# A change to a kernel

A Trainium2 kernel in Tile. Each change is traced through the code before it is run; then its result is given, and at the end why.

## The inputs

The reference program's inputs, by name, type and shape:

~~~text
L0_attn_a_x: float32 [8, 512, 256]
L0_attn_a_W_q: float32 [256, 256]
L0_attn_a_W_k: float32 [256, 256]
L0_attn_a_W_v: float32 [256, 256]
L0_attn_b_q_w: float32 [16, 64, 256]
L0_attn_b_q_b: float32 [16, 1, 64]
L0_attn_b_k_w: float32 [16, 64, 256]
L0_attn_b_k_b: float32 [16, 1, 64]
L0_attn_b_v_w: float32 [16, 64, 256]
L0_attn_b_v_b: float32 [16, 1, 64]
L0_attn_b_l_w: float32 [256, 1024]
L0_attn_b_l_b: float32 [1, 256]
L0_ffn_W_r: float32 [256, 256]
L0_ffn_W_k: float32 [256, 256]
L0_ffn_W_v: float32 [256, 256]
L0_ffn_mu_r: float32 [256]
L0_ffn_mu_k: float32 [256]
~~~

## The kernel

This version passes the check below.

~~~python
from contextlib import ExitStack
import concourse.bass as bass
import concourse.tile as tile
from concourse import mybir
from concourse._compat import with_exitstack
from concourse.masks import make_identity
F32 = mybir.dt.float32
AF = mybir.ActivationFunctionType
ALU = mybir.AluOpType
AX = mybir.AxisListType
P = 128
B, S, D = 8, 512, 256
H, HD = 16, 64
NT = S // P
KC = D // P
NP = H // 2
LN_EPS = 1e-5
NORM_EPS = 1e-12
@with_exitstack
def kernel_body(ctx: ExitStack, tc: tile.TileContext, a: dict, out: bass.AP):
    nc = tc.nc
    const = ctx.enter_context(tc.tile_pool(name="const", bufs=1))
    res = ctx.enter_context(tc.tile_pool(name="res", bufs=4))
    one = ctx.enter_context(tc.tile_pool(name="one", bufs=1))
    two = ctx.enter_context(tc.tile_pool(name="two", bufs=2))
    small = ctx.enter_context(tc.tile_pool(name="small", bufs=4))
    vpool = ctx.enter_context(tc.tile_pool(name="vpool", bufs=3))
    epool = ctx.enter_context(tc.tile_pool(name="epool", bufs=6))
    cpool = ctx.enter_context(tc.tile_pool(name="cpool", bufs=9))
    ps_sc = ctx.enter_context(tc.tile_pool(name="ps_sc", bufs=2, space=bass.MemoryType.PSUM))
    ps_cx = ctx.enter_context(tc.tile_pool(name="ps_cx", bufs=1, space=bass.MemoryType.PSUM))
    ps_mm = ctx.enter_context(tc.tile_pool(name="ps_mm", bufs=3, space=bass.MemoryType.PSUM))
    x = {}
    def load_x(b):
        x[b] = res.tile([P, NT, D], F32, tag="x", name=f"x_{b}")
        nc.sync.dma_start(out=x[b], in_=a["x"][b].rearrange("(t p) d -> p t d", p=P))
    def weight(name, shape, queue):
        t = const.tile(shape, F32, tag=name, name=name)
        queue.dma_start(out=t, in_=a[name])
        return t
    load_x(0)
    wkv = weight("wkv", [P, KC, 2 * D], nc.scalar)
    wq = weight("wq", [P, KC, D], nc.sync)
    mu = weight("mu", [P, 2, KC], nc.gpsimd)
    fr = weight("fr", [P, KC, D], nc.scalar)
    fk = weight("fk", [P, KC, D], nc.sync)
    fv = weight("fv", [P, KC, D], nc.scalar)
    qb = weight("qb", [P, NP], nc.gpsimd)
    kb = weight("kb", [P, NP], nc.gpsimd)
    vb = const.tile([P, H * HD], F32, tag="vb", name="vb")
    nc.gpsimd.dma_start(out=vb, in_=a["vb"].partition_broadcast(P))
    lb = const.tile([P, 1, D], F32, tag="lb", name="lb")
    nc.gpsimd.dma_start(out=lb[:, 0, :], in_=a["lb"].partition_broadcast(P))
    av = weight("av", [P, KC, H * HD], nc.sync)
    ak = weight("ak", [P, KC, H * HD], nc.scalar)
    aq = weight("aq", [P, KC, H * HD], nc.sync)
    load_x(1)
    al = weight("al", [P, NP, D], nc.scalar)
    ident = const.tile([P, P], F32, tag="ident", name="ident")
    make_identity(nc, ident)
    mean_s = const.tile([P, P], F32, tag="mean_s", name="mean_s")
    nc.gpsimd.memset(mean_s, 1.0 / S)
    neg_half = const.tile([P, 2 * NT], F32, tag="neg_half", name="neg_half")
    nc.gpsimd.memset(neg_half, -0.5)
    qb8 = const.tile([P, NP], F32, tag="qb8", name="qb8")
    nc.vector.tensor_scalar(qb8, qb, HD**-0.5, None, ALU.mult)
    def bank(name):
        return ps_mm.tile([P, 512], F32, tag="mm", name=name)
    def normed_t(src, name, dst, at):
        mv = small.tile([P, NT, 2], F32, tag="mv", name=f"mv_{name}")
        for t in range(NT):
            st = small.tile([P, 6], F32, tag="st", name=f"st_{name}_{t}")
            nc.vector.bn_stats(st, src[:, t, :])
            nc.vector.bn_aggr(mv[:, t, :], st)
        rstd = small.tile([P, NT], F32, tag="rstd", name=f"rstd_{name}")
        nc.gpsimd.tensor_scalar(rstd, mv[:, :, 1], LN_EPS, 1.0, ALU.add, ALU.mult)
        nc.gpsimd.tensor_tensor(rstd, rstd, neg_half[:, :NT], ALU.pow)
        yield
        xn = one.tile([P, NT, D], F32, tag="xn", name=f"xn_{name}")
        for t in range(NT):
            nc.vector.tensor_scalar(
                xn[:, t, :], src[:, t, :], mv[:, t, 0:1], rstd[:, t : t + 1],
                ALU.subtract, ALU.mult,
            )
        yield
        for kc in range(KC):
            ps = bank(f"tr_{name}_{kc}")
            for t in range(NT):
                nc.tensor.transpose(
                    ps[:, t * P : (t + 1) * P], xn[:, t, kc * P : (kc + 1) * P], ident
                )
            if kc % 2 == 0:
                nc.scalar.copy(dst[:, kc, at : at + S], ps)
            else:
                nc.vector.tensor_copy(dst[:, kc, at : at + S], ps)
        yield
    def rows(name, lhs, rhs, tp):
        ps = bank(name)
        for u in range(2):
            t = 2 * tp + u
            n = len(lhs)
            for i in range(n):
                nc.tensor.matmul(
                    ps[:, u * D : (u + 1) * D],
                    lhsT=lhs[i][:, t * P : (t + 1) * P],
                    rhs=rhs[:, i, :],
                    start=(i == 0),
                    stop=(i == n - 1),
                )
        return ps
    def ffn(xb, name):
        xp = one.tile([P, KC, S + 1], F32, tag="xp", name=f"xp_{name}")
        nc.gpsimd.memset(xp[:, :, 0:1], 0.0)
        yield from normed_t(xb, name, xp, 1)
        xr = one.tile([P, KC, S], F32, tag="xr", name=f"xr_{name}")
        xk = one.tile([P, KC, S], F32, tag="xk", name=f"xk_{name}")
        nc.gpsimd.tensor_tensor(xr, xp[:, :, 1 : S + 1], xp[:, :, 0:S], ALU.subtract)
        for i, dst in ((1, xk), (0, xr)):
            for kc in range(KC):
                nc.vector.scalar_tensor_tensor(
                    dst[:, kc, :], xr[:, kc, :], mu[:, i, kc : kc + 1], xp[:, kc, 0:S],
                    ALU.mult, ALU.add,
                )
        yield
        r = two.tile([P, NT, D], F32, tag="er", name=f"r_{name}")
        for tp in range(NT // 2):
            ps = rows(f"r_{name}_{tp}", [xr[:, kc, :] for kc in range(KC)], fr, tp)
            rt = r[:, 2 * tp : 2 * tp + 2, :].rearrange("p t d -> p (t d)")
            nc.scalar.activation(rt, ps, AF.Exp, scale=-1.0)
            nc.gpsimd.tensor_scalar(rt, rt, 1.0, 1.0, ALU.add, ALU.mult)
            nc.vector.reciprocal(rt, rt)
            yield
        ka = two.tile([P, KC, S], F32, tag="ka", name=f"ka_{name}")
        for dc in range(KC):
            ps = bank(f"k_{name}_{dc}")
            for kc in range(KC):
                nc.tensor.matmul(
                    ps, lhsT=fk[:, kc, dc * P : (dc + 1) * P], rhs=xk[:, kc, :],
                    start=(kc == 0), stop=(kc == KC - 1),
                )
            rl = two.tile([P, S], F32, tag="rl", name=f"rl_{name}_{dc}")
            nc.scalar.activation(rl, ps, AF.Relu)
            nc.vector.tensor_mul(ka[:, dc, :], ps, rl)
            yield
        for tp in range(NT // 2):
            ps = rows(f"o_{name}_{tp}", [ka[:, kc, :] for kc in range(KC)], fv, tp)
            rt = r[:, 2 * tp : 2 * tp + 2, :].rearrange("p t d -> p (t d)")
            xt = xb[:, 2 * tp : 2 * tp + 2, :].rearrange("p t d -> p (t d)")
            nc.vector.tensor_mul(rt, ps, rt)
            nc.gpsimd.tensor_tensor(xt, xt, rt, ALU.add)
            yield
    xta, vh = {}, {}
    def front(b):
        xb = x[b]
        xt = two.tile([P, KC, S], F32, tag="xt", name=f"xt_{b}")
        yield from normed_t(xb, f"a{b}", xt, 0)
        ss = small.tile([P, 2, NT], F32, tag="ss", name=f"ss_{b}")
        kv = two.tile([P, NT, D], F32, tag="ka", name=f"kv_{b}")
        qs = two.tile([P, NT, D], F32, tag="er", name=f"qs_{b}")
        for t in range(NT):
            ps = bank(f"kv_{b}_{t}")
            for kc in range(KC):
                nc.tensor.matmul(
                    ps, lhsT=xt[:, kc, t * P : (t + 1) * P], rhs=wkv[:, kc, :],
                    start=(kc == 0), stop=(kc == KC - 1),
                )
            vs = two.tile([P, D], F32, tag="av", name=f"av_{b}_{t}")
            nc.scalar.copy(vs, ps[:, D:])
            sq = two.tile([P, D], F32, tag="sq", name=f"sqk_{b}_{t}")
            nc.scalar.activation(sq, ps[:, :D], AF.Square, accum_out=ss[:, 0, t : t + 1])
            nc.vector.tensor_mul(kv[:, t, :], ps[:, :D], vs)
            yield
        for tp in range(NT // 2):
            ps = rows(f"q_{b}_{tp}", [xt[:, kc, :] for kc in range(KC)], wq, tp)
            for u in range(2):
                t = 2 * tp + u
                sq = two.tile([P, D], F32, tag="sq", name=f"sqq_{b}_{t}")
                nc.scalar.activation(
                    sq, ps[:, u * D : (u + 1) * D], AF.Square, accum_out=ss[:, 1, t : t + 1]
                )
            nc.scalar.copy(qs[:, 2 * tp : 2 * tp + 2, :].rearrange("p t d -> p (t d)"), ps)
            yield
        rn = small.tile([P, 2, NT], F32, tag="rn", name=f"rn_{b}")
        nc.gpsimd.tensor_scalar(rn, ss, NORM_EPS**2, 1.0, ALU.max, ALU.mult)
        rnf = rn.rearrange("p a t -> p (a t)")
        nc.gpsimd.tensor_tensor(rnf, rnf, neg_half, ALU.pow)
        yield
        ps = bank(f"gf_{b}")
        for t in range(NT):
            mk = two.tile([P, P], F32, tag="mk", name=f"mk_{b}_{t}")
            nc.vector.tensor_scalar(mk, mean_s, rn[:, 0, t : t + 1], None, ALU.mult)
            nc.tensor.matmul(
                ps[:, :D], lhsT=mk, rhs=kv[:, t, :], start=(t == 0), stop=(t == NT - 1)
            )
        gf = two.tile([P, D], F32, tag="gf", name=f"gf_{b}")
        nc.scalar.copy(gf, ps[:, :D])
        yield
        for t in range(NT):
            nc.vector.scalar_tensor_tensor(
                qs[:, t, :], qs[:, t, :], rn[:, 1, t : t + 1], gf, ALU.mult, ALU.mult
            )
        nc.gpsimd.tensor_tensor(xb, xb, qs, ALU.add)
        yield
        yield from ffn(xb, f"f{b}")
        xta[b] = two.tile([P, KC, S], F32, tag="xt", name=f"xta_{b}")
        yield from normed_t(xb, f"n{b}", xta[b], 0)
        nc.gpsimd.tensor_tensor(xb, xb, lb.to_broadcast([P, NT, D]), ALU.add)
        for half in range(2):
            v = vpool.tile([P, NT, 512], F32, tag="v", name=f"v_{b}_{half}")
            vh[b, half] = v
            cols = slice(half * 512, half * 512 + 512)
            for t in range(NT):
                ps = bank(f"v_{b}_{half}_{t}")
                for kc in range(KC):
                    nc.tensor.matmul(
                        ps, lhsT=xta[b][:, kc, t * P : (t + 1) * P], rhs=av[:, kc, cols],
                        start=(kc == 0), stop=(kc == KC - 1),
                    )
                nc.vector.tensor_tensor(v[:, t, :], ps, vb[:, cols], ALU.add)
                if t % 2:
                    yield
    ctxt = {}
    def tail(b):
        xb = x[b]
        for tp in range(NT // 2):
            ps = rows(f"y_{b}_{tp}", [ctxt[b, p] for p in range(NP)], al, tp)
            xt = xb[:, 2 * tp : 2 * tp + 2, :].rearrange("p t d -> p (t d)")
            nc.vector.tensor_tensor(xt, ps, xt, ALU.add)
            yield
        yield from ffn(xb, f"g{b}")
        nc.sync.dma_start(out=out[b].rearrange("(t p) d -> p t d", p=P), in_=xb)
    qk, es, sums, vsc, cps = {}, {}, {}, {}, {}
    def project(g):
        b, p = divmod(g, NP)
        cols = slice(p * P, (p + 1) * P)
        kt = two.tile([P, S], F32, tag="kt", name=f"kt_{g}")
        qt = two.tile([P, S], F32, tag="qt", name=f"qt_{g}")
        for w, dst in ((ak, kt), (aq, qt)):
            ps = bank(f"qk_{g}")
            for kc in range(KC):
                nc.tensor.matmul(
                    ps, lhsT=w[:, kc, cols], rhs=xta[b][:, kc, :],
                    start=(kc == 0), stop=(kc == KC - 1),
                )
            if dst is kt:
                nc.vector.tensor_scalar(kt, ps, kb[:, p : p + 1], None, ALU.add)
            else:
                nc.scalar.activation(
                    qt, ps, AF.Identity, bias=qb8[:, p : p + 1], scale=HD**-0.5
                )
            yield
        qk[g] = (kt, qt)
    def scores(g, c):
        kt, qt = qk[g]
        if c == 0:
            sums[g] = small.tile([P, NT, 2], F32, tag="sums", name=f"sums_{g}")
        ps = ps_sc.tile([P, 2, S], F32, tag="sc", name=f"sc_{g}_{c}")
        for j in range(2):
            hs = slice(j * HD, (j + 1) * HD)
            nc.tensor.matmul(
                ps[:, j, :], lhsT=kt[hs, c * P : (c + 1) * P], rhs=qt[hs, :],
                start=True, stop=True,
            )
        nm = small.tile([P, 2], F32, tag="nm", name=f"nm_{g}_{c}")
        nc.vector.tensor_reduce(nm, ps, AX.X, ALU.max, negate=True)
        e = epool.tile([P, 2, S], F32, tag="e", name=f"e_{g}_{c}")
        for j in range(2):
            nc.scalar.activation(
                e[:, j, :], ps[:, j, :], AF.Exp, bias=nm[:, j : j + 1],
                accum_out=sums[g][:, c, j : j + 1],
            )
        es[g, c] = e
    def scale_v(g):
        b, p = divmod(g, NP)
        rs = small.tile([P, NT, 2], F32, tag="rs", name=f"rs_{g}")
        nc.vector.reciprocal(rs, sums[g])
        vs = two.tile([P, NT, 2, HD], F32, tag="vs", name=f"vs_{g}")
        cols = slice((p % 4) * P, (p % 4 + 1) * P)
        nc.gpsimd.tensor_tensor(
            vs,
            vh[b, p // 4][:, :, cols].rearrange("p t (j d) -> p t j d", j=2),
            rs.unsqueeze(3).to_broadcast([P, NT, 2, HD]),
            ALU.mult,
        )
        vsc[g] = vs
    def context(g, c):
        if c == 0:
            cps[g] = ps_cx.tile([P, S], F32, tag="cx", name=f"cx_{g}")
        for j in range(2):
            nc.tensor.matmul(
                cps[g][j * HD : (j + 1) * HD, :], lhsT=vsc[g][:, c, j, :],
                rhs=es[g, c][:, j, :], start=(c == 0), stop=(c == NT - 1),
            )
        if c == NT - 1:
            b, p = divmod(g, NP)
            ctxt[b, p] = cpool.tile([P, S], F32, tag="ctx", name=f"ctx_{g}")
            nc.scalar.copy(ctxt[b, p], cps[g])
    def drain(steps):
        for _ in steps:
            pass
    def background(b):
        if b > 0:
            yield from tail(b - 1)
        if b + 1 < B:
            yield from front(b + 1)
    drain(front(0))
    drain(project(0))
    for c in range(NT):
        scores(0, c)
    drain(project(1))
    scale_v(0)
    STEPS = 41
    SLOTS = 6 * NT
    for b in range(B):
        if b + 2 < B:
            load_x(b + 2)
        fill = background(b)
        done = 0
        for p in range(NP):
            g = b * NP + p
            ahead = project(g + 2) if g + 2 < B * NP else iter(())
            if p == 6:
                drain(fill)
            for c in range(NT):
                if g + 1 < B * NP:
                    scores(g + 1, c)
                context(g, c)
                next(ahead, None)
                while done * SLOTS < STEPS * (p * NT + c + 1):
                    next(fill, None)
                    done += 1
            drain(ahead)
            if g + 1 < B * NP:
                scale_v(g + 1)
        drain(fill)
    drain(tail(B - 1))
def kernel(**inputs):
    import numpy as np
    import concourse.bacc as bacc
    from concourse.bass_utils import run_bass_kernel_spmd
    i = {k: np.asarray(v) for k, v in inputs.items()}
    def chunks(w):
        return np.ascontiguousarray(w.reshape(-1, P, w.shape[1]).transpose(1, 0, 2))
    def per_row(v):
        return np.ascontiguousarray(v.reshape(-1, P).T)
    A, F, T = "L0_attn_a_", "L0_ffn_", "L0_attn_b_"
    heads = {k: i[T + k + "_w"].reshape(H * HD, D).T for k in "qkv"}
    arrays = {
        "x": np.ascontiguousarray(i[A + "x"]),
        "wkv": chunks(np.concatenate([i[A + "W_k"].T, i[A + "W_v"].T], axis=1)),
        "wq": chunks(i[A + "W_q"].T),
        "fr": chunks(i[F + "W_r"].T),
        "fk": chunks(i[F + "W_k"].T),
        "fv": chunks(i[F + "W_v"].T),
        "mu": np.ascontiguousarray(
            np.stack([per_row(i[F + "mu_r"]), per_row(i[F + "mu_k"])], axis=1)
        ),
        "aq": chunks(heads["q"]),
        "ak": chunks(heads["k"]),
        "av": chunks(heads["v"]),
        "qb": per_row(i[T + "q_b"]),
        "kb": per_row(i[T + "k_b"]),
        "vb": np.ascontiguousarray(i[T + "v_b"].reshape(-1)),
        "al": chunks(i[T + "l_w"].T),
        "lb": np.ascontiguousarray(i[T + "l_b"].reshape(-1)),
    }
    nc = bacc.Bacc("TRN2", target_bir_lowering=False, num_devices=1)
    args = {
        k: nc.dram_tensor(f"in_{k}", v.shape, mybir.dt.from_np(v.dtype), kind="ExternalInput").ap()
        for k, v in arrays.items()
    }
    out = nc.dram_tensor("out_0", (B, S, D), F32, kind="ExternalOutput").ap()
    with tile.TileContext(nc) as tc:
        kernel_body(tc, args, out)
    r = run_bass_kernel_spmd(nc, [{f"in_{k}": v for k, v in arrays.items()}], core_ids=[0])
    return r.results[0]["out_0"]
~~~

## The check

Each version is built for the chip and then run in the instruction-level simulator with its race detector on. The run must end, and the outputs must be finite and agree with the reference within bounds. A version can fail by a data race, a semaphore race, a deadlock, NaN or inf, wrong values, a read of memory that it has not written, or a refusal by the build. The simulator fills memory that was never written with NaN and refuses most reads of bytes that still belong to an earlier tile. Tile gives a tile its slot at its first write; tiles of one tag take their slots in the order in which the code first writes them, while other ready work may be reordered; a deadlock over slots is found when the kernel is built.

## Change 1, to the kernel above

~~~diff
--- before.py
+++ after.py
@@ -14,8 +14,56 @@
 NT = S // P
 KC = D // P
 NP = H // 2
+PB = 2 * NP
 LN_EPS = 1e-5
 NORM_EPS = 1e-12
+BANK = 1.72
+ATT = 3.8
+class Steps:
+    def __init__(self, gen, due, now):
+        self.gen, self.due = gen, due
+        self.advance(now)
+    def advance(self, now):
+        step = next(self.gen, None)
+        self.live = step is not None
+        if self.live:
+            self.cost, wait, self.gate = step
+            self.ready = now + wait
+class Order:
+    def __init__(self):
+        self.chains, self.now, self.period = [], 0.0, -1
+    def add(self, gen, due):
+        self.chains.append(Steps(gen, due, self.now))
+    def run(self, c):
+        self.now = max(self.now, c.ready) + c.cost
+        c.advance(self.now)
+        if not c.live:
+            self.chains.remove(c)
+    def able(self):
+        a = [c for c in self.chains if c.ready <= self.now and c.gate <= self.period]
+        return min(a, key=lambda c: c.due) if a else None
+    def fill(self, budget, most=99):
+        start = self.now
+        while most:
+            c = self.able()
+            if c is None or (c.cost and self.now - start + c.cost / 2 > budget):
+                break
+            most -= c.cost > 0
+            self.run(c)
+        return self.now - start
+    def until(self, period):
+        while True:
+            late = [c for c in self.chains if c.due < period]
+            if not late:
+                return
+            c = self.able()
+            if c is None or c not in late:
+                c = min(late, key=lambda c: (c.ready, c.due))
+            self.run(c)
+    def finish(self):
+        self.period = 10**6
+        while self.chains:
+            self.run(self.able() or min(self.chains, key=lambda c: c.ready))
 @with_exitstack
 def kernel_body(ctx: ExitStack, tc: tile.TileContext, a: dict, out: bass.AP):
     nc = tc.nc
@@ -24,38 +72,45 @@
     one = ctx.enter_context(tc.tile_pool(name="one", bufs=1))
     two = ctx.enter_context(tc.tile_pool(name="two", bufs=2))
     small = ctx.enter_context(tc.tile_pool(name="small", bufs=4))
-    vpool = ctx.enter_context(tc.tile_pool(name="vpool", bufs=3))
     epool = ctx.enter_context(tc.tile_pool(name="epool", bufs=6))
-    cpool = ctx.enter_context(tc.tile_pool(name="cpool", bufs=9))
+    cpool = ctx.enter_context(tc.tile_pool(name="cpool", bufs=8))
     ps_sc = ctx.enter_context(tc.tile_pool(name="ps_sc", bufs=2, space=bass.MemoryType.PSUM))
     ps_cx = ctx.enter_context(tc.tile_pool(name="ps_cx", bufs=1, space=bass.MemoryType.PSUM))
     ps_mm = ctx.enter_context(tc.tile_pool(name="ps_mm", bufs=3, space=bass.MemoryType.PSUM))
+    ctx.enter_context(tc.manual_schedule())
     x = {}
-    def load_x(b):
+    def load_x(b, split=False):
         x[b] = res.tile([P, NT, D], F32, tag="x", name=f"x_{b}")
-        nc.sync.dma_start(out=x[b], in_=a["x"][b].rearrange("(t p) d -> p t d", p=P))
+        rows = a["x"][b].rearrange("(t p) d -> p t d", p=P)
+        if split:
+            for t in range(NT):
+                nc.sync.dma_start(out=x[b][:, t, :], in_=rows[:, t, :])
+        else:
+            nc.sync.dma_start(out=x[b], in_=rows)
     def weight(name, shape, queue):
         t = const.tile(shape, F32, tag=name, name=name)
         queue.dma_start(out=t, in_=a[name])
         return t
-    load_x(0)
+    load_x(0, split=True)
     wkv = weight("wkv", [P, KC, 2 * D], nc.scalar)
-    wq = weight("wq", [P, KC, D], nc.sync)
+    wq = weight("wq", [P, KC, D], nc.scalar)
     mu = weight("mu", [P, 2, KC], nc.gpsimd)
+    fk = weight("fk", [P, KC, D], nc.sync)
     fr = weight("fr", [P, KC, D], nc.scalar)
-    fk = weight("fk", [P, KC, D], nc.sync)
-    fv = weight("fv", [P, KC, D], nc.scalar)
+    fv = weight("fv", [P, KC, D], nc.sync)
     qb = weight("qb", [P, NP], nc.gpsimd)
     kb = weight("kb", [P, NP], nc.gpsimd)
+    ak = weight("ak", [P, KC, H * HD], nc.scalar)
+    aq = weight("aq", [P, KC, H * HD], nc.sync)
+    load_x(1)
+    av = weight("av", [P, KC, H * HD], nc.scalar)
     vb = const.tile([P, H * HD], F32, tag="vb", name="vb")
     nc.gpsimd.dma_start(out=vb, in_=a["vb"].partition_broadcast(P))
     lb = const.tile([P, 1, D], F32, tag="lb", name="lb")
     nc.gpsimd.dma_start(out=lb[:, 0, :], in_=a["lb"].partition_broadcast(P))
-    av = weight("av", [P, KC, H * HD], nc.sync)
-    ak = weight("ak", [P, KC, H * HD], nc.scalar)
-    aq = weight("aq", [P, KC, H * HD], nc.sync)
-    load_x(1)
-    al = weight("al", [P, NP, D], nc.scalar)
+    al = weight("al", [P, NP, D], nc.sync)
+    load_x(2)
+    load_x(3)
     ident = const.tile([P, P], F32, tag="ident", name="ident")
     make_identity(nc, ident)
     mean_s = const.tile([P, P], F32, tag="mean_s", name="mean_s")
@@ -64,9 +119,11 @@
     nc.gpsimd.memset(neg_half, -0.5)
     qb8 = const.tile([P, NP], F32, tag="qb8", name="qb8")
     nc.vector.tensor_scalar(qb8, qb, HD**-0.5, None, ALU.mult)
+    order = Order()
     def bank(name):
         return ps_mm.tile([P, 512], F32, tag="mm", name=name)
-    def normed_t(src, name, dst, at):
+    def normed_t(src, name, dst, at, wait):
+        yield 0, wait, 0
         mv = small.tile([P, NT, 2], F32, tag="mv", name=f"mv_{name}")
         for t in range(NT):
             st = small.tile([P, 6], F32, tag="st", name=f"st_{name}_{t}")
@@ -75,14 +132,14 @@
         rstd = small.tile([P, NT], F32, tag="rstd", name=f"rstd_{name}")
         nc.gpsimd.tensor_scalar(rstd, mv[:, :, 1], LN_EPS, 1.0, ALU.add, ALU.mult)
         nc.gpsimd.tensor_tensor(rstd, rstd, neg_half[:, :NT], ALU.pow)
-        yield
-        xn = one.tile([P, NT, D], F32, tag="xn", name=f"xn_{name}")
+        yield 0, 4.6, 0
+        xn = one.tile([P, NT, D], F32, tag=f"xn{name[0] == 'g'}", name=f"xn_{name}")
         for t in range(NT):
             nc.vector.tensor_scalar(
                 xn[:, t, :], src[:, t, :], mv[:, t, 0:1], rstd[:, t : t + 1],
                 ALU.subtract, ALU.mult,
             )
-        yield
+        yield 1.1, 2.0, 0
         for kc in range(KC):
             ps = bank(f"tr_{name}_{kc}")
             for t in range(NT):
@@ -93,45 +150,42 @@
                 nc.scalar.copy(dst[:, kc, at : at + S], ps)
             else:
                 nc.vector.tensor_copy(dst[:, kc, at : at + S], ps)
-        yield
     def rows(name, lhs, rhs, tp):
         ps = bank(name)
+        n = len(lhs)
         for u in range(2):
             t = 2 * tp + u
-            n = len(lhs)
             for i in range(n):
                 nc.tensor.matmul(
                     ps[:, u * D : (u + 1) * D],
                     lhsT=lhs[i][:, t * P : (t + 1) * P],
-                    rhs=rhs[:, i, :],
+                    rhs=rhs[i],
                     start=(i == 0),
                     stop=(i == n - 1),
                 )
         return ps
-    def ffn(xb, name):
-        xp = one.tile([P, KC, S + 1], F32, tag="xp", name=f"xp_{name}")
+    def chunks_of(w):
+        return [w[:, kc, :] for kc in range(KC)]
+    def ffn(xb, name, wait):
+        xp = one.tile([P, KC, S + 1], F32, tag=f"xp{name[0]}", name=f"xp_{name}")
         nc.gpsimd.memset(xp[:, :, 0:1], 0.0)
-        yield from normed_t(xb, name, xp, 1)
-        xr = one.tile([P, KC, S], F32, tag="xr", name=f"xr_{name}")
-        xk = one.tile([P, KC, S], F32, tag="xk", name=f"xk_{name}")
-        nc.gpsimd.tensor_tensor(xr, xp[:, :, 1 : S + 1], xp[:, :, 0:S], ALU.subtract)
+        yield from normed_t(xb, name, xp, 1, wait)
+        xr = one.tile([P, KC, S], F32, tag=f"xr{name[0]}", name=f"xr_{name}")
+        xk = one.tile([P, KC, S], F32, tag=f"xk{name[0]}", name=f"xk_{name}")
+        for kc in range(KC):
+            nc.gpsimd.tensor_tensor(
+                xr[:, kc, :], xp[:, kc, 1 : S + 1], xp[:, kc, 0:S], ALU.subtract
+            )
+        yield 0, 2.2, 0
         for i, dst in ((1, xk), (0, xr)):
             for kc in range(KC):
                 nc.vector.scalar_tensor_tensor(
                     dst[:, kc, :], xr[:, kc, :], mu[:, i, kc : kc + 1], xp[:, kc, 0:S],
                     ALU.mult, ALU.add,
                 )
-        yield
-        r = two.tile([P, NT, D], F32, tag="er", name=f"r_{name}")
-        for tp in range(NT // 2):
-            ps = rows(f"r_{name}_{tp}", [xr[:, kc, :] for kc in range(KC)], fr, tp)
-            rt = r[:, 2 * tp : 2 * tp + 2, :].rearrange("p t d -> p (t d)")
-            nc.scalar.activation(rt, ps, AF.Exp, scale=-1.0)
-            nc.gpsimd.tensor_scalar(rt, rt, 1.0, 1.0, ALU.add, ALU.mult)
-            nc.vector.reciprocal(rt, rt)
-            yield
-        ka = two.tile([P, KC, S], F32, tag="ka", name=f"ka_{name}")
+        ka = one.tile([P, KC, S], F32, tag=f"ka{name[0]}", name=f"ka_{name}")
         for dc in range(KC):
+            yield BANK, 1.9 * (dc == 0), 0
             ps = bank(f"k_{name}_{dc}")
             for kc in range(KC):
                 nc.tensor.matmul(
@@ -140,24 +194,30 @@
                 )
             rl = two.tile([P, S], F32, tag="rl", name=f"rl_{name}_{dc}")
             nc.scalar.activation(rl, ps, AF.Relu)
-            nc.vector.tensor_mul(ka[:, dc, :], ps, rl)
-            yield
+            nc.vector.scalar_tensor_tensor(ka[:, dc, :], ps, 0.5, rl, ALU.mult, ALU.mult)
+        r = one.tile([P, NT, D], F32, tag=f"r{name[0]}", name=f"r_{name}")
         for tp in range(NT // 2):
-            ps = rows(f"o_{name}_{tp}", [ka[:, kc, :] for kc in range(KC)], fv, tp)
+            yield BANK, 0, 0
+            ps = rows(f"r_{name}_{tp}", chunks_of(xr), chunks_of(fr), tp)
+            rt = r[:, 2 * tp : 2 * tp + 2, :].rearrange("p t d -> p (t d)")
+            nc.scalar.activation(rt, ps, AF.Tanh, scale=0.5)
+        for tp in range(NT // 2):
+            yield BANK, 0, 0
+            ps = rows(f"o_{name}_{tp}", chunks_of(ka), chunks_of(fv), tp)
             rt = r[:, 2 * tp : 2 * tp + 2, :].rearrange("p t d -> p (t d)")
             xt = xb[:, 2 * tp : 2 * tp + 2, :].rearrange("p t d -> p (t d)")
-            nc.vector.tensor_mul(rt, ps, rt)
+            nc.vector.scalar_tensor_tensor(rt, rt, 1.0, ps, ALU.add, ALU.mult)
             nc.gpsimd.tensor_tensor(xt, xt, rt, ALU.add)
-            yield
     xta, vh = {}, {}
     def front(b):
         xb = x[b]
-        xt = two.tile([P, KC, S], F32, tag="xt", name=f"xt_{b}")
-        yield from normed_t(xb, f"a{b}", xt, 0)
+        xt = one.tile([P, KC, S], F32, tag="xt", name=f"xt_{b}")
+        yield from normed_t(xb, f"a{b}", xt, 0, 0)
         ss = small.tile([P, 2, NT], F32, tag="ss", name=f"ss_{b}")
-        kv = two.tile([P, NT, D], F32, tag="ka", name=f"kv_{b}")
-        qs = two.tile([P, NT, D], F32, tag="er", name=f"qs_{b}")
+        kv = one.tile([P, NT, D], F32, tag="kaf", name=f"kv_{b}")
+        qs = one.tile([P, NT, D], F32, tag="rf", name=f"qs_{b}")
         for t in range(NT):
+            yield BANK, 1.2 * (t == 0), 0
             ps = bank(f"kv_{b}_{t}")
             for kc in range(KC):
                 nc.tensor.matmul(
@@ -169,9 +229,9 @@
             sq = two.tile([P, D], F32, tag="sq", name=f"sqk_{b}_{t}")
             nc.scalar.activation(sq, ps[:, :D], AF.Square, accum_out=ss[:, 0, t : t + 1])
             nc.vector.tensor_mul(kv[:, t, :], ps[:, :D], vs)
-            yield
         for tp in range(NT // 2):
-            ps = rows(f"q_{b}_{tp}", [xt[:, kc, :] for kc in range(KC)], wq, tp)
+            yield BANK, 0, 0
+            ps = rows(f"q_{b}_{tp}", chunks_of(xt), chunks_of(wq), tp)
             for u in range(2):
                 t = 2 * tp + u
                 sq = two.tile([P, D], F32, tag="sq", name=f"sqq_{b}_{t}")
@@ -179,79 +239,91 @@
                     sq, ps[:, u * D : (u + 1) * D], AF.Square, accum_out=ss[:, 1, t : t + 1]
                 )
             nc.scalar.copy(qs[:, 2 * tp : 2 * tp + 2, :].rearrange("p t d -> p (t d)"), ps)
-            yield
         rn = small.tile([P, 2, NT], F32, tag="rn", name=f"rn_{b}")
         nc.gpsimd.tensor_scalar(rn, ss, NORM_EPS**2, 1.0, ALU.max, ALU.mult)
         rnf = rn.rearrange("p a t -> p (a t)")
         nc.gpsimd.tensor_tensor(rnf, rnf, neg_half, ALU.pow)
-        yield
+        yield 0, 5.0, 0
+        nc.vector.tensor_scalar(kv[:, 0, :], kv[:, 0, :], rn[:, 0, 0:1], None, ALU.mult)
+        for t in range(1, NT):
+            nc.vector.scalar_tensor_tensor(
+                kv[:, 0, :], kv[:, t, :], rn[:, 0, t : t + 1], kv[:, 0, :], ALU.mult, ALU.add
+            )
+        yield 0.43, 2.2, 0
         ps = bank(f"gf_{b}")
-        for t in range(NT):
-            mk = two.tile([P, P], F32, tag="mk", name=f"mk_{b}_{t}")
-            nc.vector.tensor_scalar(mk, mean_s, rn[:, 0, t : t + 1], None, ALU.mult)
-            nc.tensor.matmul(
-                ps[:, :D], lhsT=mk, rhs=kv[:, t, :], start=(t == 0), stop=(t == NT - 1)
-            )
+        nc.tensor.matmul(ps[:, :D], lhsT=mean_s, rhs=kv[:, 0, :], start=True, stop=True)
         gf = two.tile([P, D], F32, tag="gf", name=f"gf_{b}")
         nc.scalar.copy(gf, ps[:, :D])
-        yield
+        yield 0, 1.0, 0
         for t in range(NT):
             nc.vector.scalar_tensor_tensor(
                 qs[:, t, :], qs[:, t, :], rn[:, 1, t : t + 1], gf, ALU.mult, ALU.mult
             )
-        nc.gpsimd.tensor_tensor(xb, xb, qs, ALU.add)
-        yield
-        yield from ffn(xb, f"f{b}")
-        xta[b] = two.tile([P, KC, S], F32, tag="xt", name=f"xta_{b}")
-        yield from normed_t(xb, f"n{b}", xta[b], 0)
+        for tp in range(NT // 2):
+            nc.gpsimd.tensor_tensor(
+                xb[:, 2 * tp : 2 * tp + 2, :], xb[:, 2 * tp : 2 * tp + 2, :],
+                qs[:, 2 * tp : 2 * tp + 2, :], ALU.add,
+            )
+        yield from ffn(xb, f"f{b}", 4.5)
+        xta[b] = two.tile([P, KC, S], F32, tag="xta", name=f"xta_{b}")
+        gen = normed_t(xb, f"n{b}", xta[b], 0, 3.0)
+        for i, (cost, wait, _) in enumerate(gen):
+            yield cost, wait, PB * (b - 1) - 2 if i == 2 else 0
         nc.gpsimd.tensor_tensor(xb, xb, lb.to_broadcast([P, NT, D]), ALU.add)
-        for half in range(2):
-            v = vpool.tile([P, NT, 512], F32, tag="v", name=f"v_{b}_{half}")
-            vh[b, half] = v
-            cols = slice(half * 512, half * 512 + 512)
-            for t in range(NT):
-                ps = bank(f"v_{b}_{half}_{t}")
-                for kc in range(KC):
-                    nc.tensor.matmul(
-                        ps, lhsT=xta[b][:, kc, t * P : (t + 1) * P], rhs=av[:, kc, cols],
-                        start=(kc == 0), stop=(kc == KC - 1),
-                    )
-                nc.vector.tensor_tensor(v[:, t, :], ps, vb[:, cols], ALU.add)
-                if t % 2:
-                    yield
-    ctxt = {}
-    def tail(b):
-        xb = x[b]
-        for tp in range(NT // 2):
-            ps = rows(f"y_{b}_{tp}", [ctxt[b, p] for p in range(NP)], al, tp)
-            xt = xb[:, 2 * tp : 2 * tp + 2, :].rearrange("p t d -> p (t d)")
-            nc.vector.tensor_tensor(xt, ps, xt, ALU.add)
-            yield
-        yield from ffn(xb, f"g{b}")
-        nc.sync.dma_start(out=out[b].rearrange("(t p) d -> p t d", p=P), in_=xb)
-    qk, es, sums, vsc, cps = {}, {}, {}, {}, {}
-    def project(g):
-        b, p = divmod(g, NP)
-        cols = slice(p * P, (p + 1) * P)
-        kt = two.tile([P, S], F32, tag="kt", name=f"kt_{g}")
-        qt = two.tile([P, S], F32, tag="qt", name=f"qt_{g}")
-        for w, dst in ((ak, kt), (aq, qt)):
-            ps = bank(f"qk_{g}")
+        order.add(values(b, 0), PB * b)
+        order.add(values(b, 1), PB * b + 7)
+    def values(b, half):
+        cols = slice(half * 512, half * 512 + 512)
+        for t in range(NT):
+            yield BANK, 1.5 * (t == 0), PB * (b - 1) + 8 + 8 * half
+            if t == 0:
+                vh[b, half] = one.tile([P, NT, 512], F32, tag=f"v{half}", name=f"v_{b}_{half}")
+            ps = bank(f"v_{b}_{half}_{t}")
             for kc in range(KC):
                 nc.tensor.matmul(
-                    ps, lhsT=w[:, kc, cols], rhs=xta[b][:, kc, :],
+                    ps, lhsT=xta[b][:, kc, t * P : (t + 1) * P], rhs=av[:, kc, cols],
                     start=(kc == 0), stop=(kc == KC - 1),
                 )
-            if dst is kt:
-                nc.vector.tensor_scalar(kt, ps, kb[:, p : p + 1], None, ALU.add)
-            else:
-                nc.scalar.activation(
-                    qt, ps, AF.Identity, bias=qb8[:, p : p + 1], scale=HD**-0.5
-                )
-            yield
-        qk[g] = (kt, qt)
+            nc.vector.tensor_tensor(vh[b, half][:, t, :], ps, vb[:, cols], ALU.add)
+    ctxt = {}
+    def project_out(b, half):
+        pairs = range(half * NP // 2, (half + 1) * NP // 2)
+        for tp in range(NT // 2):
+            yield 2 * BANK, 0, PB * b + 10 + 8 * half
+            ps = rows(
+                f"y_{b}_{half}_{tp}", [ctxt[b, p] for p in pairs],
+                [al[:, p, :] for p in pairs], tp,
+            )
+            xt = x[b][:, 2 * tp : 2 * tp + 2, :].rearrange("p t d -> p (t d)")
+            nc.vector.tensor_tensor(xt, ps, xt, ALU.add)
+        if half == 0:
+            order.add(project_out(b, 1), PB * b + 25)
+        else:
+            order.add(tail(b), PB * (b + 2) + 4)
+    def tail(b):
+        yield from ffn(x[b], f"g{b}", 1.5)
+        nc.sync.dma_start(out=out[b].rearrange("(t p) d -> p t d", p=P), in_=x[b])
+        if b + 4 < B:
+            load_x(b + 4)
+    qk, es, sums, vsc, cps = {}, {}, {}, {}, {}
+    def project(g, which):
+        b, p = divmod(g, NP)
+        w, dst = ((ak, "kt"), (aq, "qt"))[which]
+        dst = two.tile([P, S], F32, tag=dst, name=f"{dst}_{g}")
+        ps = bank(f"qk_{g}_{which}")
+        for kc in range(KC):
+            nc.tensor.matmul(
+                ps, lhsT=w[:, kc, p * P : (p + 1) * P], rhs=xta[b][:, kc, :],
+                start=(kc == 0), stop=(kc == KC - 1),
+            )
+        if which == 0:
+            nc.vector.tensor_scalar(dst, ps, kb[:, p : p + 1], None, ALU.add)
+        else:
+            nc.scalar.activation(dst, ps, AF.Identity, bias=qb8[:, p : p + 1], scale=HD**-0.5)
+        qk[g, which] = dst
+        order.now += BANK
     def scores(g, c):
-        kt, qt = qk[g]
+        kt, qt = qk[g, 0], qk[g, 1]
         if c == 0:
             sums[g] = small.tile([P, NT, 2], F32, tag="sums", name=f"sums_{g}")
         ps = ps_sc.tile([P, 2, S], F32, tag="sc", name=f"sc_{g}_{c}")
@@ -295,45 +367,40 @@
             b, p = divmod(g, NP)
             ctxt[b, p] = cpool.tile([P, S], F32, tag="ctx", name=f"ctx_{g}")
             nc.scalar.copy(ctxt[b, p], cps[g])
-    def drain(steps):
-        for _ in steps:
-            pass
-    def background(b):
-        if b > 0:
-            yield from tail(b - 1)
-        if b + 1 < B:
-            yield from front(b + 1)
-    drain(front(0))
-    drain(project(0))
-    for c in range(NT):
-        scores(0, c)
-    drain(project(1))
-    scale_v(0)
-    STEPS = 41
-    SLOTS = 6 * NT
-    for b in range(B):
-        if b + 2 < B:
-            load_x(b + 2)
-        fill = background(b)
-        done = 0
-        for p in range(NP):
-            g = b * NP + p
-            ahead = project(g + 2) if g + 2 < B * NP else iter(())
-            if p == 6:
-                drain(fill)
-            for c in range(NT):
-                if g + 1 < B * NP:
-                    scores(g + 1, c)
-                context(g, c)
-                next(ahead, None)
-                while done * SLOTS < STEPS * (p * NT + c + 1):
-                    next(fill, None)
-                    done += 1
-            drain(ahead)
-            if g + 1 < B * NP:
-                scale_v(g + 1)
-        drain(fill)
-    drain(tail(B - 1))
+    N = B * PB
+    order.add(front(0), -1)
+    order.until(0)
+    project(0, 0)
+    project(0, 1)
+    FRONT = 1.1 * 3 + BANK * 20 + 0.43
+    TAIL = 8 * BANK + 1.1 + 6 * BANK
+    left = (B - 1) * FRONT + 8 * BANK + (B - 1) * TAIL - 4 * BANK
+    for s in range(N + 2):
+        order.period = s
+        b, i = divmod(s, PB)
+        g, half = divmod(s, 2)
+        if i == 0:
+            if b + 1 < B:
+                order.add(front(b + 1), PB * (b + 1) - 3)
+        if i == 10 and b < B:
+            order.add(project_out(b, 0), PB * b + 17)
+        order.until(s)
+        if s < N:
+            for c in (2 * half, 2 * half + 1):
+                scores(g, c)
+        if s >= 2:
+            for c in (2 * half, 2 * half + 1):
+                context(g - 1, c)
+        order.now += ATT
+        if s < N and g + 1 < B * NP:
+            project(g + 1, half)
+        budget = left / max(N - s, 1)
+        done = order.fill(budget, most=1)
+        if half and s < N:
+            scale_v(g)
+        done += order.fill(budget - done)
+        left -= done
+    order.finish()
 def kernel(**inputs):
     import numpy as np
     import concourse.bacc as bacc
~~~

### Trace

**1. The hunks.**
- New `Steps`/`Order`: build-time Python that picks issue order from modelled costs, dues and gates. It touches no memory.
- Pools: `vpool` goes, `cpool` drops from 9 to 8, and `tc.manual_schedule()` is entered. Loads are reordered, x_0 is split in four, and x_2 and x_3 load early.
- `normed_t`: tags xnFalse/xnTrue. `rows`: rhs becomes a list.
- `ffn`: tags split by f/g, Tanh replaces Exp plus reciprocal, and there is a factor 0.5.
- `front`: xt, kaf and rf with one slot each. kv is summed over t before one mean matmul. xta has its own tag with two slots.
- `values`: v0/v1, one slot each. `project_out` works in two halves. `tail` loads x_{b+4}.
- Main loop: 130 half-pair periods, then `finish`.

**2. SBUF space, in bytes per partition.**
- const: 4096+2048+6144+4096+1024+24576+8192+1024, plus about 160 for the small tiles, is 51360.
- res: 16384.
- one: xn 8192, xp 2×4128, xr/xk 16384, ka 8192, r 8192, xt 4096, v 16384, which is 69696.
- two: rl 4096, xta 8192, av/sq/gf 6144, kt/qt 8192, vs 4096, which is 30720.
- small: 8 tags × 4 × 32 = 1024. epool 24576. cpool 16384.

The sum is 210144. The Trainium skill's SBUF page gives about 208 KiB usable. It fits by about 2,700. PSUM is 4+1+3 = 8 banks, unchanged.

**3. Arithmetic.** sigmoid(z) = 0.5(1+tanh(z/2)). The code has `AF.Tanh, scale=0.5`, then `(rt + 1.0) * ps`, and the 0.5 sits in `ka = ps*0.5*rl`. The product is relu(k)² · fv · sigmoid, as before. For gf, the sum over t of rn·kv is formed in kv[:,0,:], and one matmul with the constant 1/S then sums partitions, which equals the old four matmuls. `project_out` adds pairs 0–3 and then 4–7 to x, and both halves are added once.

**4. Operand legality.** `scalar_tensor_tensor(ka, ps, 0.5, rl)` and `(rt, rt, 1.0, ps)` each have one PSUM input, which VectorE allows. The in-place kv sum has all inputs starting at partition 0, so no quadrant differs. GpSimd operands (xr, xp, xb, qs) are SBUF. In `rows`, the second column group's start clears bits over the bank, not data, and the first group is already complete.

**5. Is every v written before `scale_v`?** `scale_v(g)` runs at s=2g+1. values(0,0) is due 0, so `until(1)` forces all four of its writes before scale_v(0). values(0,1) is due 7, so `until(8)` precedes scale_v(4) at s=9. In the middle, front(b) is due 16b−3, so it has ended and added values(b,·) by `until(16b-2)`. values(b,0) ends by `until(16b+1)`, the period of scale_v(8b). Reuse of v0: the old last reader is scale_v(8(b−1)+3) at 16(b−1)+7, and the gate is 16(b−1)+8. For v1, the last read is at 16b−1 and the gate is 16b. Both gates lie after the reader in issue order.

**6. xta, kt, qt.** project(8,0) runs at s=14, and front(1), due 13, is forced by `until(14)`. xta_b reuses the slot of xta_{b−2}, whose last project is at 16(b−2)+13, while front(b) is only added at 16(b−1). kt_{g+1} is written at s=2g after scores(g−1) ended at 2g−1. qt follows one period later.

**7. e, vs, cx.** At the start of each period four e tiles wait for context. Two are written, making six, and context then releases two. Six slots suffice exactly, with no writer ahead of its releasing reader. vs_g at 2g+1 follows context(g−2), which ended at 2g−1. The cx copy is emitted inside context(g,3), before the next pair's first matmul.

**8. cpool with 8.** ctx(b+1,0) is written at s=16b+19 and takes ctx(b,0)'s slot. project_out(b,0) is due 16b+17, so it is emitted by `until(16b+18)`. ctx(b+1,4) comes at 16b+27, and project_out(b,1), due 16b+25, is out by 26. Its inputs: ctx(b,7) is written at 16b+17 and the gate is 16b+18. For b=7 the gate is 130, so it runs in `finish`; context(63,3) was emitted at s=129.

**9. x slots.** x_{b+4} is loaded in tail(b), forced by `until(16b+37)`, and front(b+4) reads `x[b]` at 16b+48. On the sync queue the output DMA comes before the load that waits for it.

**10. Can two tails overlap on one-slot tags?** Adding tail(b+1) at once emits `memset(xp[:, :, 0:1])` on GpSimd. If tail(b) had not yet emitted its subtract, that memset would wait for a release behind it in the same queue, a deadlock. tail(b+1) is added when project_out(b+1,1) ends, gate 16b+34, due 16b+41. tail(b) is due 16b+36, so only periods 34–36 are open. `left` starts at 450.05, so the budget is about 3.5, two banks a period. tail(0) is added by about s=20–26 and takes the gaps in which front(2) waits (4.6, 5.0, 4.5 and so on). From s=34 it has the lowest due, and values(2,1), due 39, also goes ahead of project_out(1,1). Even a first bn step at s=34 puts its transposes and subtract near s=36. The margin is thin in that worst case, but the normal path leaves several periods. For the last pair, block 7 has no front, so tail(6) ends long before `finish`.

**11. Fronts.** xt, kaf, rf, xpf and xnFalse are therefore used in one sequence: kv is read by the gf matmul before ka_f is written, and qs by the GpSimd add before r_f. Mixed chains share mv, rstd and rl with 4, 4 and 2 slots, and at most two of the long-lived ones are alive.

**12. Weighing.** How `manual_schedule` behaves is not printed. What is printed keeps every release ahead of the writer it frees. The riskiest new access is the early memset of xpg. It is closed by tail's due `PB * (b + 2) + 4` against project_out's gate `PB * b + 10 + 8 * half`, with a deadlock the first fault should that margin fail. The forecast is a pass.

Verdict before the run: it passes the check (chance of passing: 77 in 100).

### Result

The version passed the check. It also gave the right result on a Trainium2 chip.

## Why change 1 passed

A near version deadlocked:

~~~text
DeadlockException: Deadlock detected!
Tile ctx_16_2086 (needed by I-2087, InstTensorCopy from kernel.py::366) is waiting for a slot of tag 'ctx' of pool 'cpool' (bufs=8); all of that tag's slots are held by ctx_10_1487, ctx_11_1582, ctx_12_1679, ctx_13_1783, ctx_14_1911, ctx_15_1995, ctx_8_1273, ctx_9_1374.
If the tiles on a line above must be live at the same time, raise bufs= for their tag or give some of them another tag.
  line 437, in kernel: with tile.TileContext(nc) as tc:
~~~

From that version to this one:

~~~diff
--- before.py
+++ after.py
@@ -287,18 +287,21 @@
             nc.vector.tensor_tensor(vh[b, half][:, t, :], ps, vb[:, cols], ALU.add)
     ctxt = {}
+    def project_out(b, half):
+        pairs = range(half * NP // 2, (half + 1) * NP // 2)
+        for tp in range(NT // 2):
+            yield 2 * BANK, 0, PB * b + 10 + 8 * half
+            ps = rows(
+                f"y_{b}_{half}_{tp}", [ctxt[b, p] for p in pairs],
+                [al[:, p, :] for p in pairs], tp,
+            )
+            xt = x[b][:, 2 * tp : 2 * tp + 2, :].rearrange("p t d -> p (t d)")
+            nc.vector.tensor_tensor(xt, ps, xt, ALU.add)
+        if half == 0:
+            order.add(project_out(b, 1), PB * b + 25)
+        else:
+            order.add(tail(b), PB * (b + 2) + 4)
     def tail(b):
-        xb = x[b]
-        for half in range(2):
-            pairs = range(half * NP // 2, (half + 1) * NP // 2)
-            for tp in range(NT // 2):
-                yield 2 * BANK, 1.0, PB * b + 10 + 8 * half
-                ps = rows(
-                    f"y_{b}_{half}_{tp}", [ctxt[b, p] for p in pairs],
-                    [al[:, p, :] for p in pairs], tp,
-                )
-                xt = xb[:, 2 * tp : 2 * tp + 2, :].rearrange("p t d -> p (t d)")
-                nc.vector.tensor_tensor(xt, ps, xt, ALU.add)
-        yield from ffn(xb, f"g{b}", 1.5)
-        nc.sync.dma_start(out=out[b].rearrange("(t p) d -> p t d", p=P), in_=xb)
+        yield from ffn(x[b], f"g{b}", 1.5)
+        nc.sync.dma_start(out=out[b].rearrange("(t p) d -> p t d", p=P), in_=x[b])
         if b + 4 < B:
             load_x(b + 4)
@@ -381,5 +384,5 @@
                 order.add(front(b + 1), PB * (b + 1) - 3)
         if i == 10 and b < B:
-            order.add(tail(b), PB * (b + 2) + 4)
+            order.add(project_out(b, 0), PB * b + 17)
         order.until(s)
         if s < N:
~~~

The place that the message names is `cpool` with `bufs=8`. ctx_16 is written by `nc.scalar.copy(ctxt[b, p], cps[g])` at s=35 and needs ctx_8's slot. ctx_8 is free only once both `rows` of block 1's first half, which read ctx_8 to ctx_11, are issued. `order.add(project_out(b, 0), PB * b + 17)` gives them due 33, and `until` runs every chain with `c.due < period`, so `until(34)` issues them. The second half, due 41, is out by `until(42)`; ctx_20 comes at s=43.

The near version put the same matmuls at the head of `tail`, under `order.add(tail(b), PB * (b + 2) + 4)`. For block 1 that is due 52, forced only at period 53; before that only spare budget could issue them. The message shows that it did not: ctx_16 waits while ctx_8 to ctx_15 hold all eight slots. Block 0's readers evidently came in time, since ctx_8 to ctx_15 had got slots.

The deciding rule comes from the code and the message: in a hand-ordered kernel, when no other slot of the tag can come free, the last reader of a slot must not stand behind work that waits for the write that takes the slot. The near version deadlocked in the build, so it yielded no program.

The trace in hindsight. The forecast was right. Step 8 decided it, and its numbers recount correctly.

Step 7 is false: "At the start of each period four e tiles wait". It is 0 at s=0 and 2 at s=1 and s=129; the six-slot bound still holds.

Step 12 is false: the memset "is closed by tail's due" against the gate. tail(b) is forced only at 16b+37, while block b+1's second-half gate opens at 16b+34, so an overlap stays open, as step 10 admits. For the same reason its sentence "What is printed keeps every release ahead of the writer it frees" claims too much.

Step 10's "normal path" and its claim that tail(6) ends long before `finish` are estimates: tail(6) has due 132 and the loop ends at s=129. The pass settles that doubt for this build. Step 12 leaves `manual_schedule` unknown.

To carry over. Where a hand-ordered kernel defers the readers of a pooled tile, compute the period at which they are forced out and compare it with the period of the write that takes the slot; spare budget that happens to issue them earlier guarantees nothing.
